# Edge-attention chunk loop: time-embedding sum folded into the value matmul, and the accumulator update moved later in the VectorE chunk

A Trainium2 kernel in raw Bass, reviewed for correctness before it was run.

## The reference

~~~python
import numpy as np
import jax
import jax.numpy as jnp
def _softmax(x, axis=-1):
    return jax.nn.softmax(x, axis=axis)
def _gelu(x):
    return jax.nn.gelu(x, approximate=True)
def _silu(x):
    return jax.nn.silu(x)
def _sigmoid(x):
    return jax.nn.sigmoid(x)
def _layernorm(x, axis=-1, eps=1e-05):
    m = jnp.mean(x, axis=axis, keepdims=True)
    v = jnp.var(x, axis=axis, keepdims=True)
    return (x - m) / jnp.sqrt(v + eps)
def _scatter_add(tgt, idx, src, axis=0):
    return tgt.at[idx].add(src)
def _segment_sum(src, seg, n):
    return jax.ops.segment_sum(src, seg, n)
kernel_name = 'mk_gnn_ffn_d1_gnn_r32_958f5f'
def setup_inputs(seed: int=0):
    np.random.seed(seed)
    _w = jnp.asarray
    def _rec_inputs():
        import jax
        import jax.numpy as jnp
        _gk = jax.random.key(seed)
        x = 7.22e-05 + 1 * jax.random.normal(jax.random.fold_in(_gk, 1), (3125, 256), jnp.float32)
        src = jax.random.randint(jax.random.fold_in(_gk, 2), (50000,), 0, 3125, jnp.int32)
        dst = jax.random.randint(jax.random.fold_in(_gk, 3), (50000,), 0, 3125, jnp.int32)
        _o = jnp.argsort(dst, stable=True)
        src = src[_o]
        dst = dst[_o]
        edge_attr_5 = jax.random.uniform(jax.random.fold_in(_gk, 11), (50000, 5), jnp.float32, 0.0, 99.9996)
        node_type_19 = jax.random.randint(jax.random.fold_in(_gk, 13), (3125,), 0, 19, jnp.int32)
        return (x, src, dst, edge_attr_5, node_type_19)
    x, src, dst, edge_attr_5, node_type_19 = _rec_inputs()
    def _L0_gnn_setup():
        import jax, jax.numpy as jnp
        import numpy as np
        N = 1024
        E = 4096
        IN = 256
        OUT = 256
        TD = 32
        H = 4
        T = 19
        PROJ = OUT - 2 * TD
        DK = (OUT - TD) // H
        SQRT_DK = float(np.sqrt(DK))
        LN_EPS = 1e-05
        def time_emb(t, w, b):
            return jnp.cos(jnp.log(t + 1.0)[:, None] * w[None, :] + b[None, :])
        def typed_linear(x, W, b, node_type):
            out = jnp.zeros((x.shape[0], W.shape[2]), x.dtype)
            for t in range(W.shape[0]):
                out = jnp.where((node_type == t)[:, None], x @ W[t] + b[t], out)
            return out
        def seg_softmax(att, idx, n):
            m = jax.ops.segment_max(att, idx, num_segments=n)
            e = jnp.exp(att - m[idx])
            s = jax.ops.segment_sum(e, idx, num_segments=n)
            return e / (s[idx] + 1e-16)
        key = jax.random.key(seed)
        ks = jax.random.split(key, 8)
        x = jax.random.normal(ks[0], (N, IN), jnp.float32)
        node_type = jax.random.randint(ks[1], (N,), 0, T, jnp.int32)
        edge_index = jax.random.randint(ks[2], (2, E), 0, N, jnp.int32)
        times = jax.random.uniform(ks[3], (E, 3), jnp.float32, 0.0, 100.0)
        edge_attr = jnp.concatenate([times, node_type[edge_index[0]][:, None].astype(jnp.float32), node_type[edge_index[1]][:, None].astype(jnp.float32)], axis=1)
        s = 0.02
        Wk = jax.random.normal(ks[4], (T, IN, PROJ), jnp.float32) * s
        Wq = jax.random.normal(ks[5], (T, IN, PROJ), jnp.float32) * s
        Wv = jax.random.normal(ks[6], (T, IN, PROJ), jnp.float32) * s
        bk = jnp.zeros((T, PROJ), jnp.float32)
        bq = jnp.zeros((T, PROJ), jnp.float32)
        bv = jnp.zeros((T, PROJ), jnp.float32)
        Wa = jax.random.normal(ks[7], (T, 2 * OUT, IN), jnp.float32) * s
        ba = jnp.zeros((T, IN), jnp.float32)
        gamma = jnp.ones((T, IN), jnp.float32)
        beta = jnp.zeros((T, IN), jnp.float32)
        w_time = jnp.asarray(1.0 / 10 ** np.linspace(0, 1.5, TD), jnp.float32)
        b_time = jnp.zeros((TD,), jnp.float32)
        return dict(x=x, node_type=node_type, edge_index=edge_index, edge_attr=edge_attr, Wk=Wk, bk=bk, Wq=Wq, bq=bq, Wv=Wv, bv=bv, Wa=Wa, ba=ba, gamma=gamma, beta=beta, w_time=w_time, b_time=b_time)
    _L0_gnn_all = _L0_gnn_setup()
    _L0_gnn_in = {k: v for k, v in _L0_gnn_all.items() if k in ('Wk', 'bk', 'Wq', 'bq', 'Wv', 'bv', 'Wa', 'ba', 'gamma', 'beta', 'w_time', 'b_time')}
    del _L0_gnn_all
    def _L0_ffn_setup():
        import jax, jax.numpy as jnp
        import numpy as np
        B, S, H, F, E, K = (8, 128, 256, 512, 16, 2)
        EPS = 1e-05
        key = jax.random.key(seed)
        ks = jax.random.split(key, 9)
        sc = 0.02
        return {'x': jax.random.normal(ks[0], (B, S, H), dtype=jnp.float32), 'gate_w': jax.random.normal(ks[1], (H, E), dtype=jnp.float32) * sc, 'gate_b': jnp.zeros((E,), dtype=jnp.float32), 'w1': jax.random.normal(ks[2], (E, H, F), dtype=jnp.float32) * sc, 'b1': jnp.zeros((E, F), dtype=jnp.float32), 'w2': jax.random.normal(ks[3], (E, F, H), dtype=jnp.float32) * sc, 'b2': jnp.zeros((E, H), dtype=jnp.float32), 'gamma': jnp.ones((H,), dtype=jnp.float32), 'beta': jnp.zeros((H,), dtype=jnp.float32)}
    _L0_ffn_all = _L0_ffn_setup()
    _L0_ffn_in = {k: v for k, v in _L0_ffn_all.items() if k in ('gate_w', 'gate_b', 'w1', 'b1', 'w2', 'b2', 'gamma', 'beta')}
    del _L0_ffn_all
    return {'x': x, 'src': src, 'dst': dst, 'edge_attr_5': edge_attr_5, 'node_type_19': node_type_19, 'L0_gnn_Wk': _L0_gnn_in['Wk'], 'L0_gnn_bk': _L0_gnn_in['bk'], 'L0_gnn_Wq': _L0_gnn_in['Wq'], 'L0_gnn_bq': _L0_gnn_in['bq'], 'L0_gnn_Wv': _L0_gnn_in['Wv'], 'L0_gnn_bv': _L0_gnn_in['bv'], 'L0_gnn_Wa': _L0_gnn_in['Wa'], 'L0_gnn_ba': _L0_gnn_in['ba'], 'L0_gnn_gamma': _L0_gnn_in['gamma'], 'L0_gnn_beta': _L0_gnn_in['beta'], 'L0_gnn_w_time': _L0_gnn_in['w_time'], 'L0_gnn_b_time': _L0_gnn_in['b_time'], 'L0_ffn_gate_w': _L0_ffn_in['gate_w'], 'L0_ffn_gate_b': _L0_ffn_in['gate_b'], 'L0_ffn_w1': _L0_ffn_in['w1'], 'L0_ffn_b1': _L0_ffn_in['b1'], 'L0_ffn_w2': _L0_ffn_in['w2'], 'L0_ffn_b2': _L0_ffn_in['b2'], 'L0_ffn_gamma': _L0_ffn_in['gamma'], 'L0_ffn_beta': _L0_ffn_in['beta']}
def reference(x, src, dst, edge_attr_5, node_type_19, L0_gnn_Wk, L0_gnn_bk, L0_gnn_Wq, L0_gnn_bq, L0_gnn_Wv, L0_gnn_bv, L0_gnn_Wa, L0_gnn_ba, L0_gnn_gamma, L0_gnn_beta, L0_gnn_w_time, L0_gnn_b_time, L0_ffn_gate_w, L0_ffn_gate_b, L0_ffn_w1, L0_ffn_b1, L0_ffn_w2, L0_ffn_b2, L0_ffn_gamma, L0_ffn_beta):
    import jax
    import jax.numpy as jnp
    def _L0_gnn_ref(x, node_type, edge_index, edge_attr, Wk, bk, Wq, bq, Wv, bv, Wa, ba, gamma, beta, w_time, b_time):
        import jax, jax.numpy as jnp
        import numpy as np
        N = 1024
        E = 4096
        IN = 256
        OUT = 256
        TD = 32
        H = 4
        T = 19
        PROJ = OUT - 2 * TD
        DK = (OUT - TD) // H
        SQRT_DK = float(np.sqrt(DK))
        LN_EPS = 1e-05
        def time_emb(t, w, b):
            return jnp.cos(jnp.log(t + 1.0)[:, None] * w[None, :] + b[None, :])
        def typed_linear(x, W, b, node_type):
            out = jnp.zeros((x.shape[0], W.shape[2]), x.dtype)
            for t in range(W.shape[0]):
                out = jnp.where((node_type == t)[:, None], x @ W[t] + b[t], out)
            return out
        def seg_softmax(att, idx, n):
            m = jax.ops.segment_max(att, idx, num_segments=n)
            e = jnp.exp(att - m[idx])
            s = jax.ops.segment_sum(e, idx, num_segments=n)
            return e / (s[idx] + 1e-16)
        row, col = (edge_index[0], edge_index[1])
        n = x.shape[0]
        K = typed_linear(x, Wk, bk, node_type)
        Q = typed_linear(x, Wq, bq, node_type)
        V = typed_linear(x, Wv, bv, node_type)
        e0 = time_emb(edge_attr[:, 0], w_time, b_time)
        e1 = time_emb(edge_attr[:, 1], w_time, b_time)
        e2 = time_emb(edge_attr[:, 2], w_time, b_time)
        def edge_msgs(Kn, Qn, Vn, ek, eq):
            k = jnp.concatenate([Kn, ek], axis=1).reshape(-1, H, DK)
            q = jnp.concatenate([Qn, eq], axis=1).reshape(-1, H, DK)
            att = jnp.einsum('ehd,ed->eh', k, q.sum(axis=1)) / SQRT_DK
            v = jnp.concatenate([Vn, ek], axis=1).reshape(-1, H, DK)
            return (att, v)
        att, v = edge_msgs(K[row], Q[col], V[row], e1, e2)
        att_i, v_i = edge_msgs(K[col], Q[row], V[col], e2, e1)
        att = seg_softmax(att, col, n)
        att_i = seg_softmax(att_i, row, n)
        res = (v * att[:, :, None]).reshape(-1, H * DK)
        res = jnp.concatenate([res, e0], axis=1)
        res_i = (v_i * att_i[:, :, None]).reshape(-1, H * DK)
        res_i = jnp.concatenate([res_i, e0], axis=1)
        agg = jax.ops.segment_sum(res, col, num_segments=n) + jax.ops.segment_sum(res_i, row, num_segments=n)
        h = jnp.concatenate([agg, agg], axis=1)
        o = typed_linear(h, Wa, ba, node_type)
        y = o + x
        mu = y.mean(axis=-1, keepdims=True)
        var = y.var(axis=-1, keepdims=True)
        yn = (y - mu) / jnp.sqrt(var + LN_EPS)
        return yn * gamma[node_type] + beta[node_type]
    def _L0_ffn_ref(x, gate_w, gate_b, w1, b1, w2, b2, gamma, beta):
        import jax, jax.numpy as jnp
        import numpy as np
        B, S, H, F, E, K = (8, 128, 256, 512, 16, 2)
        EPS = 1e-05
        gate_logits = x @ gate_w + gate_b
        topk_vals, topk_idx = jax.lax.top_k(gate_logits, K)
        topk_w = jax.nn.softmax(topk_vals, axis=-1)
        h = jax.nn.relu(jnp.einsum('bsh,ehf->bsef', x, w1) + b1)
        expert_out = jnp.einsum('bsef,efh->bseh', h, w2) + b2
        sel = jnp.take_along_axis(expert_out, topk_idx[:, :, :, None], axis=2)
        moe = jnp.sum(topk_w[..., None] * sel, axis=2)
        y = x + moe
        mu = jnp.mean(y, axis=-1, keepdims=True)
        var = jnp.var(y, axis=-1, keepdims=True)
        return (y - mu) / jnp.sqrt(var + EPS) * gamma + beta
    edge_index = jnp.stack([src, dst])
    x = x + _L0_gnn_ref(_layernorm(x, axis=-1), node_type_19, edge_index, edge_attr_5, L0_gnn_Wk, L0_gnn_bk, L0_gnn_Wq, L0_gnn_bq, L0_gnn_Wv, L0_gnn_bv, L0_gnn_Wa, L0_gnn_ba, L0_gnn_gamma, L0_gnn_beta, L0_gnn_w_time, L0_gnn_b_time)
    x = x + _L0_ffn_ref(_layernorm(x, axis=-1)[None], L0_ffn_gate_w, L0_ffn_gate_b, L0_ffn_w1, L0_ffn_b1, L0_ffn_w2, L0_ffn_b2, L0_ffn_gamma, L0_ffn_beta)[0]
    return x
_drawn_inputs = setup_inputs
def setup_inputs(seed=0):
    import zlib
    import numpy as np
    out = dict(_drawn_inputs(seed))
    spreads = {'L0_gnn_bk': (0.0, 0.8),
     'L0_gnn_bq': (0.0, 0.8),
     'L0_gnn_bv': (0.0, 0.8),
     'L0_gnn_ba': (0.0, 0.47),
     'L0_gnn_gamma': (1.0, 0.2),
     'L0_gnn_beta': (0.0, 0.1),
     'L0_gnn_b_time': (0.0, 0.1),
     'L0_ffn_gate_b': (0.0, 0.301),
     'L0_ffn_b1': (0.0, 0.8),
     'L0_ffn_b2': (0.0, 0.283),
     'L0_ffn_gamma': (1.0, 0.2),
     'L0_ffn_beta': (0.0, 0.1)}
    factors = {'L0_gnn_Wk': 8.0, 'L0_gnn_Wq': 8.0, 'L0_gnn_Wv': 6.537}
    for name, (base, spread) in spreads.items():
        noise = np.random.default_rng([zlib.crc32(name.encode()), seed]).standard_normal(out[name].shape)
        drawn = base * np.exp(spread * noise) if base else spread * noise
        out[name] = jnp.asarray(drawn.astype(out[name].dtype))
    for name, factor in factors.items():
        out[name] = (out[name] * factor).astype(out[name].dtype)
    return out
~~~

## The kernel before

This version passed the check below.

Parts that the change does not touch are left out, as marked.

~~~python
from contextlib import ExitStack
import concourse.bass as bass
from concourse import mybir
P = 128
F32 = mybir.dt.float32
BF16 = mybir.dt.bfloat16
I32 = mybir.dt.int32
ALU = mybir.AluOpType
ACT = mybir.ActivationFunctionType
AX_X = mybir.AxisListType.X
RMAX = bass.bass_isa.ReduceOp.max
NODES = 3125
EDGES = 50000
TILES = -(-NODES // P)
TYPES = 19
IN = 256
KC = IN // P
PROJ = 192
TD = 32
HEADS = 4
DK = 56
HD = HEADS * DK
HEAD_SCALE = 1.0 / 56.0 ** 0.5
EPS = 1e-5
WCOLS = 2 * PROJ + DK
ROW = 2 * HD
EXPERTS = 16
FF = 512
FC = FF // P
EC = 400
HG = 20
C = 4
BLOCKS = 2 * TILES
WIN = 8
WCOL = WIN * C
GMAX = -(-(2 * EDGES // C + BLOCKS + 4 * WIN) // 16) * 16
UNITS = EC // 4
PAD_SLOT = 1.3e7
ROUND = 1.5 * 2.0 ** 23
TWO_PI = 6.283185307179586
PEN = -1e30
MINIT = -1e20
SUMW = HEADS * (DK + 1)
PVW = SUMW + TD
PAY = 5
PCOL = 2 * C
PW = 3 * TD
AHEAD = WIN // 2 + 2
RING = 4
TPG = 5
NG = TILES // TPG
HALF = TPG * P // 2
EW = KC * FF + FC * IN + FC
class Chain:
    def __init__(self, eng, sem):
        self.eng, self.sem, self.base, self.n = eng, sem, 0, 0
    def mark(self, ins):
        ins.then_inc(self.sem, 1)
        self.n += 1
    def wait(self, n=None):
        self.eng.wait_ge(self.sem, self.base + (self.n if n is None else n))
    def link(self, ins):
        self.mark(ins)
        self.wait()
    def at(self, base):
        self.base, self.n = base, 0
def build(nc, cst, ids, attr, x, types, Wk, Wv, Wq, bk, bv, bq, Wa, ba, gb, wt, bt,
          gate_w, gate_b, ew, b2, fgb, out):
    with ExitStack() as ctx:
        def sb(name, shape, dt=F32):
            return ctx.enter_context(nc.sbuf_tensor(name, shape, dt))
        def sem(name):
            return ctx.enter_context(nc.semaphore(name))
        ell = nc.dram_tensor("ell", [GMAX * C * P, PAY], F32, kind="Internal").ap()
        kv = nc.dram_tensor("kv", [TILES * P + 1, ROW], F32, kind="Internal").ap()
# ... lines 76 to 96 left out
        ARENA = 26600
# ... lines 98 to 118 left out
        bank = [ctx.enter_context(nc.psum_tensor(f"bank{i}", [P, 512], F32)) for i in range(8)]
# ... lines 120 to 167 left out
        oh_type = s2.take(P)
        kvt = s2.take(ROW)
        typrow = accflat[:, 0:TILES * P]
        typrow_i = typrow.bitcast(I32)
        s3 = Arena()
        payw = s3.take(RING * WCOL, PAY)
        payw_i = payw.bitcast(I32)
        emb = s3.take(2 * WCOL, 3, TD)
        piece = s3.take(P)
        piecet = s3.take(P)
        rnd = s3.take(2, C * PW)
        embw = s3.take(PCOL, 3, TD)
        embb = s3.take(PCOL, 3, TD)
        penal = s3.take(2 * WCOL)
        roundc = s3.take(1)
        idx = [s3.take(C, dt=I32) for _ in range(4)]
        rows = s3.take(4 * C, ROW)
        qe = s3.take(C, DK)
        prod = s3.take(C, HEADS, DK)
        att = [s3.take(C + 1, HEADS) for _ in range(2)]
        ex = [s3.take(C + 1, HEADS) for _ in range(2)]
        pv = [s3.take(C + 1, SUMW) for _ in range(2)]
        pvh = [v.rearrange("p c (h d) -> p c h d", h=HEADS) for v in pv]
        wtb = s3.take(2, TD)
        s4 = Arena()
        w_out = s4.take(KC, TYPES, IN)
        at_b = s4.at
        w_low = s4.take(TYPES, IN)
        xm4 = arena[:, at_b:at_b + TYPES * IN].rearrange("p (t k n) -> p t k n", t=TYPES, k=KC)
        b_out = s4.take(IN)
        gb_sb = s4.take(2 * IN)
        xt4 = s4.take(KC, P)
        xtile4 = s4.take(2, IN)
        oh_type4 = s4.take(P)
        part = s4.take(2, HD)
        inv = s4.take(BLOCKS, HEADS)
        typrow4 = s4.take(TILES * P)
        typrow4_i = typrow4.bitcast(I32)
        xraw = arena[:, 0:TILES * IN].rearrange("p (t n) -> p t n", t=TILES)
        ln4 = s4.take(2, IN)
        xn2 = accflat[:, 0:TILES * IN].rearrange("p (t n) -> p t n", t=TILES)
        s5 = Arena()
        xn2t = s5.take(KC, TILES * P)
        wexp = s5.take(2, EW)
        ht = s5.take(2, FC, TPG * P)
        moe = s5.take(TILES, IN)
        logit = s5.take(TILES, EXPERTS)
        sel1 = s5.take(TILES, EXPERTS)
        sel2 = s5.take(TILES, EXPERTS)
        cand = s5.take(TILES, EXPERTS)
        gate = s5.take(TILES, EXPERTS)
        top = s5.take(6, TILES)
        xt5 = s5.take(2, IN)
        tt5 = s5.take(2, KC, P)
        gw_sb = s5.take(KC, EXPERTS)
        gb16 = s5.take(EXPERTS)
        b2_sb = s5.take(IN)
        gt_sb = s5.take(P)
        gstat = s5.take(EXPERTS)
        fgb_sb = s5.take(2 * IN)
        names = """s_con s_ids s_attr s_x s_wt s_w s_typ s_out s_dve s_ln s_sq s_zero s_oh s_hps s_hcp s_deg s_mdeg
            s_start s_rows s_copy s_oht s_pg s_slot s_hold s_fill s_kvz s_log s_xtile s_tp s_xt s_mask s_kmm s_kout
            s_kvw s_ohty s_payw s_idx s_gap s_ang s_dvw s_emb s_ex s_pe s_pvd s_dv3 s_pa0 s_pa1 s_g0 s_g1 s_g2 s_g3 s_pvc s_ptp s_ptc s_pang s_rnd s_pen
            s_pool3 s_sc0 s_sc1 s_agg s_init s_dvf s_dvs s_xn
            s_last s_w40 s_w41 s_w4m s_gb s_typ4 s_x4 s_tp4 s_xt4 s_m4 s_mm4 s_y4 s_oht4
            s_bn s_xraw s_gbp s_z4 s_x5 s_tp5 s_t5 s_w5 s_gps s_lg s_xn2 s_e5 s_e5d s_gst s_gtp
            s_gt s_b2p s_hp s_relu s_op s_acc5 s_we0 s_we1 s_o5 s_dv4 s_mo""".split()
        S = {n: sem(n) for n in names}
        s_pa, s_sc = ([S[f"{n}{i}"] for i in range(2)] for n in ("s_pa", "s_sc"))
        s_g = [S[f"s_g{i}"] for i in range(4)]
        s_we, s_w4 = [S["s_we0"], S["s_we1"]], [S["s_w40"], S["s_w41"]]
        block = ctx.enter_context(nc.Block())
        GROUPS = EC // HG
        def chunk_range(eng, b):
            lo = eng.value_load(start_i[0:1, bass.ds(b, 1)], min_val=0, max_val=GMAX - 64)
            hi = eng.value_load(start_i[0:1, bass.ds(b + 1, 1)], min_val=1, max_val=GMAX - 48)
            return lo, hi
        def chunk_total(eng):
            return eng.value_load(start_i[0:1, BLOCKS:BLOCKS + 1], min_val=BLOCKS, max_val=GMAX - 48)
        def flat(ap):
            return ap.rearrange("p o n -> p (o n)")
        @block.sync
        def _(sp):
            sp.dma_start(con[:, :], cst).then_inc(S["s_con"], 16)
# ... lines 252 to 277 left out
            with sp.Fori(0, TILES, 1) as t:
                row = sp.snap(t * P + 1)
                sp.wait_ge(S["s_kout"], 3 * t + 3)
                sp.dma_start(kv[bass.ds(row, P), :], kvt).then_inc(S["s_kvw"], 16)
            sp.wait_ge(S["s_kvw"], 16 * TILES)
            total = chunk_total(sp)
            sp.dma_start(wtb[:, 0, :], wt.to_broadcast([P, TD])).then_inc(S["s_wt"], 16)
            sp.dma_start(wtb[:, 1, :], bt.to_broadcast([P, TD])).then_inc(S["s_wt"], 16)
            def window(w, at):
                sp.dma_start(payw[:, at, :].rearrange("p (i c) w -> p i (c w)", c=C),
                             ell_win[w, :, :, :].rearrange("o p i w -> (o p) i w")).then_inc(S["s_payw"], 16)
            for w in range(RING - 1):
                if w:
                    sp.wait_ge(S["s_payw"], 16 * w)
                window(slice(w, w + 1), slice(w * WCOL, (w + 1) * WCOL))
            pieces_done, indices_done, loaded = (sp.alloc_register(n) for n in ("pieces", "indices", "loaded"))
            with sp.Fori(RING - 1, (total - 1) // WIN + 3, 1) as w:
# ... lines 295 to 297 left out
                sp.reg_mov(loaded, 16 * w)
                sp.wait_ge(S["s_pvc"], pieces_done)
                sp.wait_ge(S["s_pen"], pieces_done)
                sp.wait_ge(S["s_idx"], indices_done)
                sp.wait_ge(S["s_payw"], loaded)
                window(bass.ds(w_at, 1), bass.ds(at, WCOL))
            sp.wait_ge(S["s_last"], 1)
            sp.wait_ge(S["s_pool3"], 1)
            sp.wait_ge(S["s_payw"], 16 * ((total + WIN - 1) // WIN + 2))
            for k in range(KC):
                sp.dma_start(w_out[:, k, :, :], Wa[:, k, :, :]).then_inc(s_w4[k], 16)
# ... lines 309 to 335 left out
        def _(pool):
# ... lines 337 to 356 left out
            total = chunk_total(pool)
            pool.wait_ge(S["s_kvw"], 16 * TILES)
            pool.wait_ge(S["s_kvz"], 32)
            HELD = 1 + 2 * (UNITS + 1)
            def gather(g, j):
                pool.wait_ge(S["s_payw"], 16 * (g // WIN + 1))
                pool.tensor_copy(idx[j], payw_i[:, bass.ds((g % (RING * WIN)) * C, C), 0:1]
                                 .rearrange("p c o -> p (c o)")).then_inc(S["s_idx"], 1)
                pool.wait_ge(S["s_idx"], g + 1)
                hold(g + HELD)
                for c in range(C):
# ... lines 368 to 370 left out
            for j in range(4):
                if j == 3:
                    pool.wait_ge(S["s_pvd"], 1)
                gather(j, j)
            rounds = (total + 5) // 4
            with pool.Fori(1, rounds, 1) as h:
                for j in range(4):
                    pool.wait_ge(S["s_pvd"], 4 * h + j - 2)
                    pool.wait_ge(s_g[j], 16 * C * h)
                    gather(4 * h + j, j)
# ... lines 381 to 385 left out
        def _(act):
# ... lines 387 to 401 left out
            def typed_in(t, first=False):
                act.wait_ge(S["s_tp"], t + 1)
                if not first:
                    act.wait_ge(S["s_mask"], TYPES * t)
                act.copy(xt, bank[2][:, 0:IN].rearrange("p (k n) -> p k n", k=KC)).then_inc(S["s_xt"], 1)
            def kv_out(t, first=False):
                act.wait_ge(S["s_kmm"], TYPES * (t + 1))
                if not first:
                    act.wait_ge(S["s_kvw"], 16 * t)
                act.copy(kvt[:, 0:PROJ], bank[3][:, 0:PROJ]).then_inc(S["s_kout"], 1)
                act.copy(kvt[:, HD:HD + PROJ], bank[3][:, PROJ:2 * PROJ]).then_inc(S["s_kout"], 1)
                act.copy(flat(qs[:, bass.ds(t, 1), :]), bank[3][:, 2 * PROJ:WCOLS]).then_inc(S["s_kout"], 1)
            typed_in(0, True)
            typed_in(1)
# ... lines 416 to 420 left out
            def piece_in(i):
                act.wait_ge(S["s_payw"], 16 * (i // (WIN // 2) + 1))
                if not (isinstance(i, int) and i == 0):
                    act.wait_ge(S["s_ptp"], i)
                act.copy(piece[:, 0:PCOL * PAY], payw[:, bass.ds((i % (RING * WIN // 2)) * PCOL, PCOL), :]
                         .rearrange("p c w -> p (c w)")).then_inc(S["s_pvc"], 1)
            def piece_turned(i):
                act.wait_ge(S["s_ptp"], i + 1)
                if not (isinstance(i, int) and i == 0):
                    act.wait_ge(S["s_pang"], i)
                act.copy(piecet[0:PCOL * PAY, :], bank[2][0:PCOL * PAY, 0:P]).then_inc(S["s_ptc"], 1)
            def rounded(i):
                act.wait_ge(S["s_pang"], i + 1)
                if not (isinstance(i, int) and i == 0):
                    act.wait_ge(S["s_ang"], i)
                act.activation(rnd[:, 0, :], bank[3][:, 0:C * PW], ACT.Identity, bias=roundc)
                act.activation(rnd[:, 1, :], bank[4][:, 0:C * PW], ACT.Identity, bias=roundc).then_inc(S["s_rnd"], 1)
            def cosines(w):
                act.wait_ge(S["s_ang"], (WIN // 2) * (w + 1))
                at = bass.ds((w % 2) * WCOL, WCOL)
                act.activation(emb[:, at, :, :], emb[:, at, :, :], ACT.Sin, scale=-TWO_PI).then_inc(S["s_emb"], 1)
            def embed_rows(g, j):
                act.wait_ge(s_g[j], 16 * C * (g // 4 + 1))
                act.wait_ge(S["s_emb"], g // WIN + 1)
                src = emb[:, bass.ds((g % (2 * WIN)) * C, C), 1, :]
                for k in range(2):
                    act.copy(rows[:, j * C:(j + 1) * C, HD * k + PROJ:HD * k + HD], src).then_inc(S["s_gap"], 1)
            def exponentials(g, b):
                act.wait_ge(S["s_ex"], g + 2)
                act.activation(pvh[b][:, :, :, DK], ex[b], ACT.Exp, scale=HEAD_SCALE).then_inc(S["s_pe"], 1)
            def attend(g, j):
                exponentials(g, j % 2)
                embed_rows(g + 2, (j + 2) % 4)
                if j % 2 == 0:
                    piece_in(g // 2 + AHEAD + 2)
                else:
                    piece_turned(g // 2 + AHEAD + 2)
                    rounded(g // 2 + AHEAD + 1)
            act.wait_ge(S["s_init"], 1)
            for i in range(AHEAD + 2):
                piece_in(i)
                piece_turned(i)
                if i < AHEAD + 1:
                    rounded(i)
            cosines(0)
            embed_rows(0, 0)
            embed_rows(1, 1)
            total = chunk_total(act)
            with act.Fori(0, total, 1) as g:
                with act.If(g % 2 == 0):
                    with act.If(g % 4 == 0):
                        attend(g, 0)
                    with act.Else():
                        attend(g, 2)
                    with act.If(g % WIN == 2):
                        cosines((g + 2 * AHEAD) // WIN)
                with act.Else():
# ... lines 478 to 481 left out
            def typed_in4(t, first=False):
                act.wait_ge(S["s_tp4"], t + 1)
                if not first:
                    act.wait_ge(S["s_m4"], TYPES * t)
                act.copy(xt4, bank[2][:, 0:IN].rearrange("p (k n) -> p k n", k=KC)).then_inc(S["s_xt4"], 1)
            typed_in4(0, True)
            with act.Fori(1, TILES, 1) as t:
# ... lines 489 to 492 left out
            def turned5(t, b):
                act.wait_ge(S["s_tp5"], t + 1)
                src = bank[b][:, 0:IN].rearrange("p (k n) -> p k n", k=KC)
                act.copy(tt5[:, b, :, :], src)
                act.copy(xn2t[:, :, bass.ds(t * P, P)], src).then_inc(S["s_t5"], 1)
            turned5(0, 0)
            with act.Fori(0, TILES // 2, 1) as i:
# ... lines 500 to 503 left out
            with act.Fori(0, TILES, 1) as t:
                act.wait_ge(S["s_gtp"], t + 1)
                act.copy(gt_sb[0:EXPERTS, :], bank[2][0:EXPERTS, 0:P]).then_inc(S["s_gt"], 1)
            def relu(e, b, gi, first=False):
                it = (2 * e + b) * NG + gi
# ... lines 509 to 526 left out
        def _(pe):
            def counts(n, b, l, first=False):
# ... lines 529 to 531 left out
                for c in range(HG):
                    last = pe.matmul(bank[b][:, c * TILES:(c + 1) * TILES], ohl[:, b, c, :],
                                     ohh[:, b, c, 0:TILES], start=True, stop=True)
                last.then_inc(S["s_hps"], 1)
            def places(i, b, l):
                n = 2 * i + b + 1 + l * UNITS
# ... lines 538 to 541 left out
                for c in range(4):
                    pe.matmul(bank[4 + b][:, c * P:(c + 1) * P], lohs[:, b, c, 0:1].to_broadcast([P, P]),
                              identb, start=True, stop=False)
                    last = pe.matmul(bank[4 + b][:, c * P:(c + 1) * P], lohs[:, b, c, 1:2].to_broadcast([P, P]),
                                     identb, start=False, stop=True)
                last.then_inc(S["s_copy"], 1)
                pe.wait_ge(S["s_oht"], n)
                for c in range(4):
                    pe.matmul(bank[6 + b][:, (2 * c) * TILES:(2 * c + 1) * TILES], oht[:, b, c, :],
                              flat(excl[:, bass.ds((2 * i + b) * 4 + c, 1), :]), start=True, stop=True)
                    last = pe.matmul(bank[6 + b][:, (2 * c + 1) * TILES:(2 * c + 2) * TILES], oht[:, b, c, :],
                                     base, start=True, stop=True)
                last.then_inc(S["s_pg"], 1)
            for l in range(2):
                for b in range(2):
# ... lines 557 to 563 left out
            def turn(t, b, first=False):
# ... lines 565 to 567 left out
                for k in range(KC):
                    last = pe.transpose(bank[2][:, k * P:(k + 1) * P], xtile[:, b, k * P:(k + 1) * P], ident)
                last.then_inc(S["s_tp"], 1)
            def typed(t, first=False):
                pe.wait_ge(S["s_ohty"], t + 1)
                if not first:
                    pe.wait_ge(S["s_kout"], 3 * t)
                pe.matmul(bank[3][:, 0:WCOLS], oh_type[0:TYPES, :], b_kvq[0:TYPES, :], start=True, stop=False)
                for y in range(TYPES):
                    pe.wait_ge(S["s_mask"], TYPES * t + y + 1)
                    for k in range(KC):
                        last = pe.matmul(bank[3][:, 0:WCOLS], xm[:, y, k, :], w_kvq[:, k, y, :], start=False,
                                         stop=(y == TYPES - 1 and k == KC - 1))
                    last.then_inc(S["s_kmm"], 1)
            turn(0, 0, True)
            turn(1, 1)
# ... lines 584 to 586 left out
                    turn(2 * i + b + 2, b)
                    typed(2 * i + b + 1)
            turn(TILES - 1, (TILES - 1) % 2)
            typed(TILES - 2)
            typed(TILES - 1)
            def piece_turn(i):
                pe.wait_ge(S["s_pvc"], i + 1)
                if not (isinstance(i, int) and i == 0):
                    pe.wait_ge(S["s_ptc"], i)
                pe.transpose(bank[2][:, 0:P], piece, ident).then_inc(S["s_ptp"], 1)
            def piece_angles(i):
                pe.wait_ge(S["s_ptc"], i + 1)
                if not (isinstance(i, int) and i == 0):
                    pe.wait_ge(S["s_ang"], i)
                for k in range(2):
                    last = pe.matmul(bank[3 + k][:, 0:C * PW], piecet[0:PCOL * PAY, :],
                                     embw[0:PCOL * PAY, k * C:(k + 1) * C, :, :].rearrange("p c k d -> p (c k d)"),
                                     start=True, stop=True)
                last.then_inc(S["s_pang"], 1)
            def chunk(g, b):
                pe.wait_ge(S["s_pvd"], g + 2)
                for c in range(C):
                    pe.matmul(bank[b][:, 0:SUMW], ident, pv[b][:, c, :], start=(c == 0), stop=(c == C - 1))
                for c in range(C):
                    last = pe.matmul(bank[b][:, SUMW:PVW], ident,
                                     flat(emb[:, bass.ds((g % (2 * WIN)) * C + c, 1), 0, :]),
                                     start=(c == 0), stop=(c == C - 1))
                last.then_inc(s_pa[b], 1)
            total = chunk_total(pe)
            pe.wait_ge(S["s_init"], 1)
            for i in range(AHEAD + 2):
                piece_turn(i)
                piece_angles(i)
            with pe.Fori(0, total, 1) as g:
                with pe.If(g % 2 == 0):
                    chunk(g, 0)
                    piece_turn(g // 2 + AHEAD + 2)
                with pe.Else():
                    chunk(g, 1)
                    piece_angles(g // 2 + AHEAD + 2)
            def turn4(t, b, first=False):
                pe.wait_ge(S["s_x4"], t + 1)
                if not first:
                    pe.wait_ge(S["s_xt4"], t)
                for k in range(KC):
                    last = pe.transpose(bank[2][:, k * P:(k + 1) * P], xtile4[:, b, k * P:(k + 1) * P], ident)
                last.then_inc(S["s_tp4"], 1)
            def typed4(t, first=False):
                pe.wait_ge(S["s_oht4"], t + 1)
# ... lines 636 to 638 left out
                for y in range(TYPES):
                    pe.wait_ge(S["s_m4"], TYPES * t + y + 1)
                    for k in range(KC):
                        last = pe.matmul(bank[3][:, 0:IN], xm4[:, y, k, :], w_out[:, k, y, :], start=False,
                                         stop=(y == TYPES - 1 and k == KC - 1))
                    last.then_inc(S["s_mm4"], 1)
            pe.wait_ge(S["s_gb"], 32)
            turn4(0, 0, True)
# ... lines 647 to 659 left out
            def turn5(t, b):
                pe.wait_ge(S["s_x5"], t + 1)
                for k in range(KC):
                    last = pe.transpose(bank[b][:, k * P:(k + 1) * P], xt5[:, b, k * P:(k + 1) * P], ident)
                last.then_inc(S["s_tp5"], 1)
            def gates(t, b):
                pe.wait_ge(S["s_t5"], t + 1)
# ... lines 667 to 677 left out
            with pe.Fori(0, TILES, 1) as t:
                pe.wait_ge(S["s_gst"], t + 1)
                pe.transpose(bank[2][0:EXPERTS, 0:P], gstat, ident).then_inc(S["s_gtp"], 1)
                pe.wait_ge(S["s_gt"], t + 1)
                pe.matmul(bank[3][:, 0:IN], gt_sb[0:EXPERTS, :], b2_sb[0:EXPERTS, :], start=True, stop=True)\
                    .then_inc(S["s_b2p"], 1)
            def hidden(e, b, gi, first=False):
# ... lines 685 to 687 left out
                for f in range(FC):
                    for hh in range(2):
                        if not first or f > 1:
                            pe.wait_ge(S["s_relu"], it * FC * 2 + f * 2 + hh - 3)
                        for k in range(KC):
                            last = pe.matmul(bank[2 * (f % 2) + hh][:, 0:HALF],
                                             wexp[:, b, k * FF + f * P:k * FF + (f + 1) * P],
                                             xn2t[:, k, (2 * gi + hh) * HALF:(2 * gi + hh + 1) * HALF],
                                             start=(k == 0), stop=(k == KC - 1))
                        last.then_inc(S["s_hp"], 1)
            def outs(e, b, gi, first=False):
                it = (2 * e + b) * NG + gi
                hb = (b * NG + gi) % 2
                pe.wait_ge(S["s_relu"], (it + 1) * FC * 2)
                for ti in range(TPG):
# ... lines 703 to 707 left out
                    for f in range(FC):
                        last = pe.matmul(place, ht[:, hb, f, ti * P:(ti + 1) * P],
                                         wexp[:, b, KC * FF + f * IN:KC * FF + (f + 1) * IN],
                                         start=(f == 0), stop=(f == FC - 1))
                    last.then_inc(S["s_op"], 1)
            order = [(b, gi) for b in range(2) for gi in range(NG)]
            def pair(e, first=False, final=False):
# ... lines 715 to 727 left out
        def _(dve):
# ... lines 729 to 742 left out
            for l in range(2):
                ch.mark(dve.tensor_scalar(pay_i[:, l, :, 0], ids_i[:, 1 - l, :], 1.0, None, ALU.add))
                ch.mark(dve.memset(pay[:, l, :, PAY - 1], 1.0))
            ch.wait()
            def one_hots(n, b, l, first=False):
                if not first:
# ... lines 749 to 858 left out
            with dve.Fori(0, TILES, 1) as t:
                dve.bn_stats(flat(stats[:, bass.ds(t, 1), :]), flat(xn[:, bass.ds(t, 1), :])).then_inc(S["s_dvs"], 1)
            dve.wait_ge(S["s_dvs"], TILES)
            ln_rest(1)
# ... lines 863 to 880 left out
            def masks(t, first=False):
                if not first:
                    dve.wait_ge(S["s_kmm"], TYPES * (t - 1) + 1)
                dve.tensor_scalar(oh_type[0:TYPES, :], typrow[0:TYPES, bass.ds(t * P, P)], pidx[0:TYPES, :], None,
                                  ALU.is_equal).then_inc(S["s_ohty"], 1)
                dve.wait_ge(S["s_xt"], t + 1)
                kinds = typrow[:, bass.ds(t * P, P)].unsqueeze(1).to_broadcast([P, KC, P])
# ... lines 888 to 901 left out
            masks(TILES - 1)
            dve.wait_ge(S["s_kvw"], 16 * TILES)
            dve.wait_ge(S["s_xn"], TILES)
            dve.wait_ge(S["s_wt"], 32)
# ... lines 906 to 912 left out
            ch.mark(dve.tensor_scalar(wtb[:, 1, :], wtb[:, 1, :], TWO_PI / 4, None, ALU.add))
            ch.wait()
            for b in range(2):
                ch.mark(dve.memset(pvh[b][:, C, :, DK], 1.0))
            ch.link(dve.tensor_scalar(wtb, wtb, 1.0 / TWO_PI, None, ALU.mult))
            for k, emb_part in enumerate((embw, embb)):
                sel = (embsel[:, 0:3 * PCOL].rearrange("p (c k) -> p c k", c=PCOL) if k == 0
                       else embsel[:, 3 * PCOL:4 * PCOL].unsqueeze(2).to_broadcast([P, PCOL, 3]))
                ch.mark(dve.tensor_tensor(emb_part, sel.unsqueeze(3).to_broadcast([P, PCOL, 3, TD]),
                                          wtb[:, k, :].unsqueeze(1).unsqueeze(1).to_broadcast([P, PCOL, 3, TD]),
                                          ALU.mult))
            ch.wait()
            ch.link(dve.tensor_tensor(embw, embw, embb, ALU.add))
            for b in range(2):
                dve.memset(bank[b][:, :], 0.0).then_inc(s_pa[b], 1)
                dve.wait_ge(s_pa[b], 1)
            dve.memset(ex[0], 0.0).then_inc(S["s_ex"], 1)
            dve.wait_ge(S["s_ex"], 1)
            dve.memset(init_done[:, :], 0.0).then_inc(S["s_init"], 1)
            def angles(i):
                at = bass.ds((i % WIN) * PCOL, PCOL)
                dve.wait_ge(S["s_rnd"], i + 1)
                if not (isinstance(i, int) and i == 0):
                    dve.wait_ge(S["s_pen"], i)
                dve.tensor_scalar(penal[:, at], payw_i[:, bass.ds((i % (RING * WIN // 2)) * PCOL, PCOL), 0], 0.0, PEN,
                                  ALU.is_equal, ALU.mult).then_inc(S["s_pen"], 1)
                for k in range(2):
                    ins = dve.scalar_tensor_tensor(
                        emb[:, bass.ds((i % WIN) * PCOL + k * C, C), :, :].rearrange("p c k d -> p (c k d)"),
                        rnd[:, k, :], ROUND, bank[3 + k][:, 0:C * PW], ALU.subtract, ALU.subtract)
                ins.then_inc(S["s_ang"], 1)
            def fold(prev, b):
                c3.link(scale(prev, b))
                c3.mark(add(prev, b))
            def scale(prev, b):
                tot = acc_all[:, bass.ds(prev, 1), 0:SUMW].rearrange("p o (h d) -> p (o h) d", h=HEADS)
                return dve.tensor_tensor(tot, tot, pvh[b][:, C, :, DK].unsqueeze(2).to_broadcast([P, HEADS, DK + 1]),
                                         ALU.mult)
            def add(prev, b):
                tot = flat(acc_all[:, bass.ds(prev, 1), :])
                return dve.tensor_tensor(tot, tot, bank[b][:, 0:PVW], ALU.add)
            def chunk(g, b, own, prev2):
                at = bass.ds((g % (2 * WIN)) * C, C)
                dve.wait_ge(S["s_emb"], g // WIN + 1)
                c3.mark(dve.tensor_tensor(qe[:, :, DK - TD:DK], emb[:, at, 2, :],
                                          own[:, DK - TD:DK].unsqueeze(1).to_broadcast([P, C, TD]), ALU.add))
                dve.wait_ge(s_pa[b], g // 2 + 1)
                c3.mark(scale(prev2, b))
                c3.wait(1)
                dve.wait_ge(S["s_gap"], 2 * g + 2)
                keys = rows[:, bass.ds((g % 4) * C, C), 0:HD].rearrange("p c (h d) -> p c h d", h=HEADS)
                c3.mark(dve.tensor_tensor(prod, keys, qe.unsqueeze(2).to_broadcast([P, C, HEADS, DK]), ALU.mult))
                c3.wait(2)
                c3.mark(add(prev2, b))
                c3.wait(3)
                dve.wait_ge(S["s_ex"], g + 1)
                c3.mark(dve.tensor_reduce(att[b][:, 0:C, :], prod, AX_X, ALU.add))
                values_before(g, 1 - b)
                c3.wait(5)
                c3.mark(dve.tensor_tensor(att[b][:, 0:C, :], att[b][:, 0:C, :],
                                          penal[:, at].unsqueeze(2).to_broadcast([P, C, HEADS]), ALU.add))
                if b == 0:
                    angles(g // 2 + AHEAD)
                c3.wait(6)
                c3.link(dve.tensor_reduce(att[1 - b][:, C, :], att[b].rearrange("p c h -> p h c"), AX_X, ALU.max))
                dve.tensor_tensor(ex[b], att[b], att[1 - b][:, C, :].unsqueeze(1).to_broadcast([P, C + 1, HEADS]),
                                  ALU.subtract).then_inc(S["s_ex"], 1)
            def values_before(g, b):
                dve.wait_ge(S["s_pe"], g + 1)
                vals = rows[:, bass.ds(((g + 3) % 4) * C, C), HD:ROW].rearrange("p c (h d) -> p c h d", h=HEADS)
                dve.tensor_tensor(pvh[b][:, 0:C, :, 0:DK], vals, pvh[b][:, 0:C, :, DK].unsqueeze(3)
                                  .to_broadcast([P, C, HEADS, DK]), ALU.mult).then_inc(S["s_pvd"], 1)
            c3 = Chain(dve, S["s_dv3"])
            PER = 7
            for i in range(AHEAD):
                angles(i)
            dve.memset(ex[1], 0.0).then_inc(S["s_pe"], 1)
            total = chunk_total(dve)
            before, before2 = (dve.alloc_register(n) for n in ("block_before", "block_before2"))
            dve.reg_mov(before, 0)
            dve.reg_mov(before2, 0)
            with dve.Fori(0, 2, 1) as l:
                with dve.Fori(0, TILES, 1) as tile:
                    blk = l * TILES + tile
                    lo, hi = chunk_range(dve, blk)
                    own = flat(qs[:, bass.ds(tile, 1), :])
                    dve.wait_ge(S["s_ex"], lo + 1)
                    c3.at(lo * PER + blk * 3)
                    for b in range(2):
                        c3.mark(dve.memset(att[b][:, C, :], MINIT))
                    c3.mark(dve.tensor_scalar(qe[:, :, 0:DK - TD], own[:, 0:DK - TD].unsqueeze(1)
                                              .to_broadcast([P, C, DK - TD]), 0.0, None, ALU.add))
                    with dve.Fori(lo, hi, 1) as g:
                        prev2 = dve.snap(before2, min_val=0, max_val=BLOCKS - 1)
                        for b in range(2):
                            with (dve.Else() if b else dve.If(g % 2 == 0)):
                                c3.at(g * PER + (blk + 1) * 3)
                                chunk(g, b, own, prev2)
                                assert c3.n == PER, c3.n
                        dve.reg_mov(before2, before)
                        dve.reg_mov(before, blk)
            prev2 = dve.snap(before2, min_val=0, max_val=BLOCKS - 1)
            for b in range(2):
                with (dve.Else() if b else dve.If(total % 2 == 0)):
                    c3.at(total * PER + BLOCKS * 3)
                    dve.wait_ge(s_pa[b], total // 2 + 1)
                    if b == 0:
                        angles(total // 2 + AHEAD)
                    fold(prev2, b)
                    values_before(total, 1 - b)
                    dve.wait_ge(s_pa[1 - b], (total + 1) // 2 + 1)
                    c3.wait()
                    fold(BLOCKS - 1, 1 - b)
            dve.memset(ex[1], 0.0).then_inc(S["s_pvd"], 4)
            dve.wait_ge(S["s_gap"], 2 * total + 4)
            dve.wait_ge(S["s_emb"], (total + 5) // WIN + 1)
            dve.wait_ge(S["s_ptp"], (total + 1) // 2 + AHEAD + 2)
            dve.wait_ge(S["s_pang"], total // 2 + AHEAD + 2)
            dve.wait_ge(S["s_rnd"], total // 2 + AHEAD + 1)
            dve.wait_ge(S["s_ang"], total // 2 + AHEAD + 1)
            dve.wait_ge(S["s_dv3"], total * PER + BLOCKS * 3 + 4)
            dve.wait_ge(S["s_pool3"], 1)
            ch.mark(dve.tensor_scalar(inv, acc[:, :, :, DK], 1e-16, None, ALU.add))
            dve.memset(init_done[:, :], 0.0).then_inc(S["s_last"], 1)
            ch.wait()
            ch.link(dve.reciprocal(inv, inv))
            for k in range(KC):
# ... lines 1040 to 1044 left out
            def tile_in4(t, b, first=False):
                if not first:
                    dve.wait_ge(S["s_tp4"], t - 1)
                for l in range(2):
                    blk = bass.ds(t + l * TILES, 1)
                    c4.mark(dve.tensor_tensor(part[:, l, :].rearrange("p (h d) -> p h d", h=HEADS),
                                              acc[:, blk, :, 0:DK].rearrange("p o h d -> p (o h) d"),
                                              flat(inv[:, blk, :]).unsqueeze(2).to_broadcast([P, HEADS, DK]), ALU.mult))
                c4.wait()
                c4.link(dve.tensor_tensor(xtile4[:, b, 0:HD], part[:, 0, :], part[:, 1, :], ALU.add))
                dve.tensor_tensor(xtile4[:, b, HD:IN], flat(esum[:, bass.ds(t, 1), :]),
                                  flat(esum[:, bass.ds(t + TILES, 1), :]), ALU.add).then_inc(S["s_x4"], 1)
            def one_hot4(t):
                dve.tensor_scalar(oh_type4[0:TYPES, :], typrow4[0:TYPES, bass.ds(t * P, P)], pidx[0:TYPES, :], None,
# ... lines 1059 to 1070 left out
            def residual4(t):
# ... lines 1072 to 1074 left out
                dve.wait_ge(S["s_y4"], t + 1)
                dve.bn_stats(flat(stats[:, bass.ds(t, 1), :]), tl).then_inc(S["s_bn"], 1)
            c4 = Chain(dve, S["s_dv4"])
            PER4 = 3
# ... lines 1079 to 1100 left out
            def scale4(t, first=False):
# ... lines 1102 to 1110 left out
                c4.link(dve.tensor_tensor(tl, ln4[:, 0, :], xraw[:, ti, :].rearrange("p o n -> p (o n)"), ALU.add))
                dve.bn_stats(flat(stats[:, ti, :]), tl).then_inc(S["s_z4"], 1)
            scale4(0, True)
            with dve.Fori(1, TILES, 1) as t:
# ... lines 1115 to 1160 left out
            def bias5(t, first=False):
                if not first:
                    dve.wait_ge(S["s_mo"], t)
                dve.tensor_scalar(gstat, flat(gate[:, bass.ds(t, 1), :]), 0.0, None, ALU.add).then_inc(S["s_gst"], 1)
                dve.wait_ge(S["s_b2p"], t + 1)
                dve.tensor_scalar(flat(moe[:, bass.ds(t, 1), :]), bank[3][:, 0:IN], 0.0, None, ALU.add)\
# ... lines 1167 to 1182 left out
            with dve.Fori(0, TILES, 1) as t:
                dve.bn_stats(flat(stats[:, bass.ds(t, 1), :]), flat(moe[:, bass.ds(t, 1), :])).then_inc(S["s_bn"], 1)
            dve.wait_ge(S["s_bn"], 2 * TILES)
            ln_rest(4)
# ... lines 1187 to 1193 left out
def kernel(x, src, dst, edge_attr_5, node_type_19, L0_gnn_Wk, L0_gnn_bk, L0_gnn_Wq, L0_gnn_bq, L0_gnn_Wv, L0_gnn_bv,
# ... lines 1195 to 1228 left out
    for name, v in ins.items():
        v = np.ascontiguousarray(v)
        arrays[f"in_{name}_dram"] = v
        args[name] = nc.dram_tensor(f"in_{name}_dram", v.shape, mb.dt.from_np(v.dtype), kind="ExternalInput").ap()
    args["out"] = nc.dram_tensor("out_dram", (TILES * P, IN), mb.dt.float32, kind="ExternalOutput").ap()
# ... lines 1234 to 1237 left out
~~~

## The change

Each chunk summed its weighted values and its plain time embeddings with two groups of four identity matmuls. ScalarE now copies the chunk's first time embedding into 32 extra columns of `pv[b]` behind a new semaphore `s_e0`, so one group of four 260-column matmuls produces both sums. On VectorE, the rescale and add of chunk g-2 move behind the score reduction and `values_before`, so the wait for TensorE comes later and these operations fill gaps in the score chain. Two register expressions that were used several times per chunk are snapped once.

~~~diff
--- before.py
+++ after.py
@@ -185,10 +185,10 @@
         qe = s3.take(C, DK)
         prod = s3.take(C, HEADS, DK)
         att = [s3.take(C + 1, HEADS) for _ in range(2)]
         ex = [s3.take(C + 1, HEADS) for _ in range(2)]
-        pv = [s3.take(C + 1, SUMW) for _ in range(2)]
-        pvh = [v.rearrange("p c (h d) -> p c h d", h=HEADS) for v in pv]
+        pv = [s3.take(C + 1, PVW) for _ in range(2)]
+        pvh = [v[:, :, 0:SUMW].rearrange("p c (h d) -> p c h d", h=HEADS) for v in pv]
         wtb = s3.take(2, TD)
         s4 = Arena()
         w_out = s4.take(KC, TYPES, IN)
         at_b = s4.at
@@ -226,9 +226,9 @@
         gstat = s5.take(EXPERTS)
         fgb_sb = s5.take(2 * IN)
         names = """s_con s_ids s_attr s_x s_wt s_w s_typ s_out s_dve s_ln s_sq s_zero s_oh s_hps s_hcp s_deg s_mdeg
             s_start s_rows s_copy s_oht s_pg s_slot s_hold s_fill s_kvz s_log s_xtile s_tp s_xt s_mask s_kmm s_kout
-            s_kvw s_ohty s_payw s_idx s_gap s_ang s_dvw s_emb s_ex s_pe s_pvd s_dv3 s_pa0 s_pa1 s_g0 s_g1 s_g2 s_g3 s_pvc s_ptp s_ptc s_pang s_rnd s_pen
+            s_kvw s_ohty s_payw s_idx s_gap s_ang s_dvw s_emb s_ex s_pe s_pvd s_dv3 s_pa0 s_pa1 s_g0 s_g1 s_g2 s_g3 s_pvc s_ptp s_ptc s_pang s_rnd s_pen s_e0
             s_pool3 s_sc0 s_sc1 s_agg s_init s_dvf s_dvs s_xn
             s_last s_w40 s_w41 s_w4m s_gb s_typ4 s_x4 s_tp4 s_xt4 s_m4 s_mm4 s_y4 s_oht4
             s_bn s_xraw s_gbp s_z4 s_x5 s_tp5 s_t5 s_w5 s_gps s_lg s_xn2 s_e5 s_e5d s_gst s_gtp
             s_gt s_b2p s_hp s_relu s_op s_acc5 s_we0 s_we1 s_o5 s_dv4 s_mo""".split()
@@ -447,8 +447,9 @@
                     act.copy(rows[:, j * C:(j + 1) * C, HD * k + PROJ:HD * k + HD], src).then_inc(S["s_gap"], 1)
             def exponentials(g, b):
                 act.wait_ge(S["s_ex"], g + 2)
                 act.activation(pvh[b][:, :, :, DK], ex[b], ACT.Exp, scale=HEAD_SCALE).then_inc(S["s_pe"], 1)
+                act.copy(pv[b][:, 0:C, SUMW:PVW], emb[:, bass.ds((g % (2 * WIN)) * C, C), 0, :]).then_inc(S["s_e0"], 1)
             def attend(g, j):
                 exponentials(g, j % 2)
                 embed_rows(g + 2, (j + 2) % 4)
                 if j % 2 == 0:
@@ -604,14 +605,11 @@
                                      start=True, stop=True)
                 last.then_inc(S["s_pang"], 1)
             def chunk(g, b):
                 pe.wait_ge(S["s_pvd"], g + 2)
+                pe.wait_ge(S["s_e0"], g + 1)
                 for c in range(C):
-                    pe.matmul(bank[b][:, 0:SUMW], ident, pv[b][:, c, :], start=(c == 0), stop=(c == C - 1))
-                for c in range(C):
-                    last = pe.matmul(bank[b][:, SUMW:PVW], ident,
-                                     flat(emb[:, bass.ds((g % (2 * WIN)) * C + c, 1), 0, :]),
-                                     start=(c == 0), stop=(c == C - 1))
+                    last = pe.matmul(bank[b][:, 0:PVW], ident, pv[b][:, c, :], start=(c == 0), stop=(c == C - 1))
                 last.then_inc(s_pa[b], 1)
             total = chunk_total(pe)
             pe.wait_ge(S["s_init"], 1)
             for i in range(AHEAD + 2):
@@ -951,30 +949,30 @@
             def add(prev, b):
                 tot = flat(acc_all[:, bass.ds(prev, 1), :])
                 return dve.tensor_tensor(tot, tot, bank[b][:, 0:PVW], ALU.add)
             def chunk(g, b, own, prev2):
-                at = bass.ds((g % (2 * WIN)) * C, C)
+                at = bass.ds(dve.snap((g % (2 * WIN)) * C, min_val=0, max_val=2 * WCOL - C), C)
                 dve.wait_ge(S["s_emb"], g // WIN + 1)
                 c3.mark(dve.tensor_tensor(qe[:, :, DK - TD:DK], emb[:, at, 2, :],
                                           own[:, DK - TD:DK].unsqueeze(1).to_broadcast([P, C, TD]), ALU.add))
-                dve.wait_ge(s_pa[b], g // 2 + 1)
-                c3.mark(scale(prev2, b))
                 c3.wait(1)
                 dve.wait_ge(S["s_gap"], 2 * g + 2)
                 keys = rows[:, bass.ds((g % 4) * C, C), 0:HD].rearrange("p c (h d) -> p c h d", h=HEADS)
                 c3.mark(dve.tensor_tensor(prod, keys, qe.unsqueeze(2).to_broadcast([P, C, HEADS, DK]), ALU.mult))
                 c3.wait(2)
-                c3.mark(add(prev2, b))
-                c3.wait(3)
                 dve.wait_ge(S["s_ex"], g + 1)
                 c3.mark(dve.tensor_reduce(att[b][:, 0:C, :], prod, AX_X, ALU.add))
                 values_before(g, 1 - b)
-                c3.wait(5)
+                dve.wait_ge(s_pa[b], g // 2 + 1)
+                c3.mark(scale(prev2, b))
+                c3.wait(3)
                 c3.mark(dve.tensor_tensor(att[b][:, 0:C, :], att[b][:, 0:C, :],
                                           penal[:, at].unsqueeze(2).to_broadcast([P, C, HEADS]), ALU.add))
+                c3.wait(4)
+                c3.mark(add(prev2, b))
                 if b == 0:
                     angles(g // 2 + AHEAD)
-                c3.wait(6)
+                c3.wait(5)
                 c3.link(dve.tensor_reduce(att[1 - b][:, C, :], att[b].rearrange("p c h -> p h c"), AX_X, ALU.max))
                 dve.tensor_tensor(ex[b], att[b], att[1 - b][:, C, :].unsqueeze(1).to_broadcast([P, C + 1, HEADS]),
                                   ALU.subtract).then_inc(S["s_ex"], 1)
             def values_before(g, b):
@@ -1003,11 +1001,12 @@
                     c3.mark(dve.tensor_scalar(qe[:, :, 0:DK - TD], own[:, 0:DK - TD].unsqueeze(1)
                                               .to_broadcast([P, C, DK - TD]), 0.0, None, ALU.add))
                     with dve.Fori(lo, hi, 1) as g:
                         prev2 = dve.snap(before2, min_val=0, max_val=BLOCKS - 1)
+                        marks = dve.snap(g * PER + (blk + 1) * 3, min_val=3, max_val=GMAX * PER)
                         for b in range(2):
                             with (dve.Else() if b else dve.If(g % 2 == 0)):
-                                c3.at(g * PER + (blk + 1) * 3)
+                                c3.at(marks)
                                 chunk(g, b, own, prev2)
                                 assert c3.n == PER, c3.n
                         dve.reg_mov(before2, before)
                         dve.reg_mov(before, blk)
~~~

## The check

The check is the build for the chip, then a run in the instruction-level simulator with its race detector on. The run must end, and the outputs must be finite and agree with the reference within bounds. The ways it can end:

A. it passes
B. a data race: two accesses to the same memory (SBUF, PSUM or DRAM) that nothing orders, a PSUM bank conflict among them
C. a semaphore race: a wait that different increments can meet, or an increment or clear that is not ordered with a wait and can change what the wait sees
D. deadlock or hang: instructions wait on each other for ever, whether the build finds the cycle, the simulator stops, or the run times out
E. NaN or inf turns up in an output or on the way
F. wrong values: finite, but they differ from the reference by more than the check allows
G. a read of memory that was never written or still holds another tile's data, or an access out of bounds
H. the build refuses the kernel: no space, an operand or instruction that the hardware rules do not allow, or a check of the builder such as low-precision accumulation
I. the chip stops the program with an error

## The review, before the run

**`pv[b]`, the least trusted place.** It now has three writers. ScalarE writes the exponentials and the embedding copy, and VectorE writes the values.
- Reader: PE `chunk(g)` waits for `s_pvd >= g + 2` (values of g, written in VectorE chunk g+1) and `s_e0 >= g + 1` (g+1 copies). All 260 columns of rows 0..3 are written by then. Row C, columns 228..259, is never read.
- Reuse: the copy for g must follow PE's reads for g-2. ScalarE waits for `s_ex >= g + 2`, so `ex` of chunk g is done. VectorE passed `dve.wait_ge(s_pa[b], g // 2 + 1)` before that `ex`. `s_pa` starts at 1 from the memset, so this means PE chunk g-2 is complete.
- Row C: `scale` of chunk g reads the factor of g-2. It is mark 4, and the final link waits for 7 before `ex`, so the next Exp cannot overtake it.
- The copy of g-1 can run beside `values_before(g)` on the same buffer. The bytes are disjoint (228..259 against 0..227 of each row). Only a detector that compares hulls would object.

**`emb` ring, 16 chunks.** PE no longer reads it; the ScalarE copy does.
- Read after write: `embed_rows(g)` waited for `s_emb >= g // WIN + 1` two chunks earlier, or in the prologue for 0 and 1.
- Write after read: in even chunk g, `angles(g // 2 + 6)` writes chunks g+12 and g+13, the slots of g-4 and g-3. It still follows the `s_pa` wait. PE chunk g-2 required `s_e0 >= g - 1`, so copies 0..g-2 are finished. At g=4, PE chunk 2 implies three copies, and slots 0 and 1 are free. The tail's `angles` also follows an `s_pa` wait.

**`s_dv3` counts.** The marks are qe 1, prod 2, reduce 3, scale 4, mask 5, add 6, max 7, and `PER` stays 7.
- `wait(3)` guards the mask add on `att`, `wait(4)` guards `add` after `scale`, and `wait(5)` guards the max.
- Waiting for n after issuing n+1 was already done in the old chunk.
- The link covers `add` before the next chunk's `scale`, a block change included.

**PSUM.** `add` on `bank[b]` completes before chunk g ends. PE `chunk(g)` needs `values_before` of chunk g+1, so it cannot overwrite the bank early. Meanwhile PE `chunk(g-1)` uses the other bank. 260 fp32 columns fit the 512-column limit that the Trainium skill's "PSUM — Partial Sum Buffer" page gives. One accumulation group per bank replaces two.

**Deadlock.** PE chunk g-2 already depended on Exp of g-2 through `s_pvd`. The copy directly follows that Exp, so `s_e0` adds no cycle. Moving the `s_pa` wait later only relaxes VectorE. Both ScalarE and PE loop `total` times, so `s_e0` ends at `total`.

**Arena.** Region s3 grows by 320 words, from 20137 to 20457 of 26600. `pv` is [17793, 20393) and `wtb` follows. The `wtb` load still follows all `s_kvw` completions. In s4, `typrow4` overlaps `pv`. `s_last` comes after the last `s_pa` wait, which implies all copies and PE reads are done.

**Uninitialised reads.** `values_before(0, 1)` reads the zeros that a VectorE memset put in `pv[1]`, as before, now about 256 words further. The visible sizes put `xm` there, probably written in full; its layout is in left-out lines. The product is overwritten before use.

**Shapes and build.** `pvh` rows no longer merge, which gives three free dimensions, as the `qe` broadcast already has. The copy mirrors `embed_rows`. The snapped `at` peaks at 60, and 60+4 is 64. `marks` is at most 25039·7+150 = 175423, below `GMAX * PER` = 175616. One more semaphore is within the 256 on the core, of which some are reserved.

**Numerics.** These are the same fp32 products and sums. `scale` touches 228 columns and `add` touches 260, as before.

Chances: A 88%, B 4%, C 1%, D 2%, E 1%, F 1%, G 1%, H 2%, I 0%.
Forecast: A.

## The result

The version passed the check.

## Which parts matter

Each of these was run through the same check:

- the change without its part at lines 608 to 613 (from `for c in range(C):`) of the kernel before: was refused by the build ("AssertionError: matmul output free dimension mismatch: expected 260 (rhs free dimension), but got 228 /   line 1236, in kernel: build(nc, **args) /   line 527, in build: @block.tensor")
- the change without its part at lines 971 to 1009 (from `c3.wait(5)`) of the kernel before: was refused by the build ("AssertionError: 5 /   line 1228, in kernel: build(nc, **args) /   line 725, in build: @block.vector")

## Why

The version holds because PE waits for the new ScalarE copy into `pv[b]`, and the copy stands behind the same `s_pa` and `s_ex` chain that already held back the Exp. Every moved VectorE operation also still finishes inside its own chunk.

**`pv[b]`, copy before matmul.** `exponentials(g, b)` issues the embedding copy after the Exp and raises `s_e0` to g+1. PE `chunk(g)` has `pe.wait_ge(S["s_e0"], g + 1)` beside `pe.wait_ge(S["s_pvd"], g + 2)`. The second wait alone would not do. It follows `values_before` of chunk g+1, which waits on `s_pe`, and it is the Exp, placed before the copy, that raises `s_pe`. Without the `s_e0` wait the matmul could read columns 228 to 259 while they are being written (not run).

**`pv[b]`, matmul before the next copy.** The copy of g follows `act.wait_ge(S["s_ex"], g + 2)`, which VectorE reaches only after `dve.wait_ge(s_pa[b], g // 2 + 1)` in chunk g. The memset supplies the first count of `s_pa[b]`, so that wait means PE chunk g-2 is done. The `s_pa` wait moved later but stayed ahead of the `ex` subtraction. Placed after it, Exp and copy of an odd g could overwrite rows that PE chunk g-2 still reads (not run).

**The row C factor.** `scale` in chunk g reads the factor that Exp of g-2 wrote. `c3.link` on the max waits for all seven marks, `scale` among them, before `ex` is issued, so Exp of g cannot overtake the read.

**PSUM.** `values_before(g, 1 - b)` now comes before `add(prev2, b)`. It raises `s_pvd` to g+1 and so may release PE chunk g-1, which writes `bank[1 - b]`. PE chunk g, which writes `bank[b]`, needs g+2, which VectorE raises after the link of chunk g. The `s_e0` wait holds PE chunk g back as well: the copy of g follows the `ex` subtraction of chunk g, and so the link that covers `add`.

**`emb`.** In even chunk g, `angles` rewrites the slots of chunks g-4 and g-3. The `s_pa` wait of chunk g-1 already implies PE chunk g-3, hence `s_e0 >= g - 2` and copies 0 to g-3. The reuse therefore does not depend on where the moved wait stands.

**Counts.** The marks are qe 1, prod 2, reduce 3, scale 4, mask 5, add 6, max 7. `c3.wait(3)`, `c3.wait(4)` and `c3.wait(5)` name the producers of the mask, `add` and max.

**The runs with a part left out.** Without the matmul part the build stopped with "expected 260 (rhs free dimension), but got 228". The wider `pv` rows and the `0:PVW` output must go together. Without the later VectorE part it stopped with "AssertionError: 5", from `assert c3.n == PER, c3.n`. Two marks had been taken out and not put back.

Both runs ended in the builder, so they show shape and count coupling, not ordering. The ordering rests on the code and on the pass of the whole version under the race detector. That pass also closes the concern that the copy and `values_before` might be reported as overlapping on one buffer. No run tested the `s_e0` wait, the place of the `s_pa` wait or the snaps alone, and nothing shown says whether the loop became faster.

## On a chip

A pass in the simulator does not show chip timing, and nothing shown measures it. The code, however, orders the accesses to `pv`, `emb` and the sum banks traced above by semaphores, and while `add` reads one sum bank the chunk that PE may run writes the other. The Trainium skill's page "VectorE: DVE Perf Modes" warns that a same-engine read after write is not safe by itself on trn2; here `c3.wait(4)` stands between `scale` and `add`, and `c3.wait(5)` between the mask and the max.

## The review in hindsight

The forecast was right. The deciding step was following `s_pa` back to its memset, so that `dve.wait_ge(s_pa[b], g // 2 + 1)` means PE chunk g-2, and then seeing that this wait still precedes the `ex` that releases ScalarE. That chain closes the reuse of `pv[b]` against PE's reads. The mark table and the check that PE chunk g-1 uses the other bank closed the reordering.

Two statements were loose. The review says the scratch read in `pv[1]` sits "about 256 words further". The start moves by 160 words and each row by 32 more, so the shift runs from 160 words in row 0 to 256 in row 3. It also ties the safety of the `emb` reuse to the `s_pa` wait of the same chunk, although the wait of chunk g-1 already covers the slots that `angles` rewrites. Neither changes the conclusion. The one race concern that the review named was a detector that compares hulls, and the pass answers that.

## What to carry to other kernels

When one engine takes over part of a buffer that another engine fills, give its write its own count, make the reader wait for both, and check that reuse is still chained to the last reader. When an accumulator update is moved behind a step that signals another engine, write out which trip that signal releases and which bank the released trip writes. Widening an operand changes every instruction that takes whole rows of it; here the matmul that still wrote 228 columns was refused by the build. A counted chain with an assertion on its length turns a lost marked operation into a build error, but it says nothing about whether each wait names the right producer.
